# A change to a kernel

A Trainium2 kernel in Tile for eight cores. Each change is traced through the code before it is run; then its result is given, and at the end why.

## The inputs

From the reference program:

~~~python
kernel_name = 'mk_xattn_ffn_d1_seqx_r4_77a25b'
~~~

The reference program's inputs, by name, type and shape, before any split over the cores:

~~~text
x: bfloat16 [4, 1024, 256]
ctx_1024: bfloat16 [4, 154, 256]
L0_xattn_ln_m_g: bfloat16 [256]
L0_xattn_ln_m_b: bfloat16 [256]
L0_xattn_ln_l_g: bfloat16 [256]
L0_xattn_ln_l_b: bfloat16 [256]
L0_xattn_Wq: bfloat16 [256, 1024]
L0_xattn_Wkv: bfloat16 [256, 2048]
L0_xattn_Wout: bfloat16 [1024, 256]
L0_ffn_Wg: bfloat16 [256, 8]
L0_ffn_bg: bfloat16 [8]
L0_ffn_W1: bfloat16 [8, 256, 1024]
L0_ffn_b1: bfloat16 [8, 1024]
L0_ffn_W2: bfloat16 [8, 1024, 256]
L0_ffn_b2: bfloat16 [8, 256]
~~~

## The kernel

This version passes the check below.

~~~python
from concourse import mybir, bass
from concourse.replica_groups import get_cc_xor_peer_info
F32 = mybir.dt.float32
BF = mybir.dt.bfloat16
AF = mybir.ActivationFunctionType
ALU = mybir.AluOpType
AX = mybir.AxisListType
def input_shard_spec():
    return {
        "x": (("core_a", "core_b"), None, None),
        "ctx_1024": (("core_a", "core_b"), None, None),
        "L0_xattn_Wq": (None, "hbm"),
        "L0_xattn_Wout": ("hbm", None),
    }
def kernel(tc, ins, outs):
    nc = tc.nc
    out = outs[0][:, :, :].flatten_outer_dims()
    x, ctx = ins["x"], ins["ctx_1024"]
    KT_SIZES = [128] * 9 + [26]
    with (
        tc.sbuf_pool(name="const", bufs=1) as cp,
        tc.sbuf_pool(name="work", bufs=2) as wp,
        tc.sbuf_pool(name="pp", bufs=4) as ppool,
        tc.psum_pool(name="ps", bufs=2) as ps,
        tc.psum_pool(name="po", bufs=1) as po,
        tc.psum_pool(name="pg", bufs=2) as pg,
    ):
        pid = nc.sync.partition_id()
        h = pid % 2
        own0 = nc.sync.snap(h * 512)
        oth0 = nc.sync.snap(512 - h * 512)
        idn = cp.tile([128, 128], BF, name="idn")
        nc.gpsimd.memset(idn[:], 0.0)
        nc.gpsimd.affine_select(out=idn[:], in_=idn[:], pattern=[[-1, 128]], compare_op=ALU.not_equal, fill=1.0, base=0, channel_multiplier=1)
        xs = cp.tile([128, 8, 256], BF, name="xs")
        nc.sync.dma_start(out=xs[:, 0:4, :], in_=x[0, bass.ds(oth0, 512), :].rearrange("(t p) d -> p t d", p=128))
        nc.sync.dma_start(out=xs[:, 4:8, :], in_=x[0, bass.ds(own0, 512), :].rearrange("(t p) d -> p t d", p=128))
        cs = cp.tile([128, 2, 256], BF, name="cs")
        nc.scalar.dma_start(out=cs[:, 0, :], in_=ctx[0, 0:128, :])
        nc.scalar.dma_start(out=cs[0:26, 1, :], in_=ctx[0, 128:154, :])
        gb = cp.tile([128, 4, 2], BF, name="gb")
        for i, nm in enumerate(("ln_l_g", "ln_l_b", "ln_m_g", "ln_m_b")):
            nc.scalar.dma_start(out=gb[:, i, :], in_=ins["L0_xattn_" + nm].rearrange("(k p) -> p k", p=128))
        gbf = cp.tile([128, 4, 2], F32, name="gbf")
        nc.vector.tensor_copy(gbf[:], gb[:])
        wq = cp.tile([128, 2, 512], BF, name="wq")
        nc.scalar.dma_start(out=wq[:], in_=ins["L0_xattn_Wq"].rearrange("(k p) n -> p k n", p=128))
        wk = cp.tile([128, 2, 512], BF, name="wk")
        wv = cp.tile([128, 2, 512], BF, name="wv")
        wkv = ins["L0_xattn_Wkv"].rearrange("(k p) n -> p k n", p=128)
        nc.sync.dma_start(out=wk[:], in_=wkv[:, :, bass.ds(own0, 512)])
        nc.sync.dma_start(out=wv[:], in_=wkv[:, :, bass.ds(nc.sync.snap(own0 + 1024), 512)])
        wo = cp.tile([128, 4, 256], BF, name="wo")
        nc.sync.dma_start(out=wo[:], in_=ins["L0_xattn_Wout"].rearrange("(j p) n -> p j n", p=128))
        wg = cp.tile([128, 2, 8], BF, name="wg")
        nc.sync.dma_start(out=wg[:], in_=ins["L0_ffn_Wg"].rearrange("(k p) n -> p k n", p=128))
        bgr = cp.tile([1, 8], BF, name="bgr")
        nc.sync.dma_start(out=bgr[:], in_=ins["L0_ffn_bg"][None, :])
        b2 = cp.tile([8, 256], BF, name="b2")
        nc.sync.dma_start(out=b2[:], in_=ins["L0_ffn_b2"][:, :])
        b1 = cp.tile([128, 8, 8], BF, name="b1")
        nc.sync.dma_start(out=b1[:], in_=ins["L0_ffn_b1"].rearrange("e (c p) -> p e c", p=128))
        b1f = cp.tile([128, 8, 8], F32, name="b1f")
        w1 = cp.tile([128, 8, 2, 1024], BF, name="w1")
        w2 = cp.tile([128, 8, 8, 256], BF, name="w2")
        for e in range(8):
            nc.sync.dma_start(out=w1[:, e, :, :], in_=ins["L0_ffn_W1"][e].rearrange("(k p) n -> p k n", p=128))
            nc.sync.dma_start(out=w2[:, e, :, :], in_=ins["L0_ffn_W2"][e].rearrange("(k p) n -> p k n", p=128))
        nc.gpsimd.tensor_copy(b1f[:], b1[:])
        def stats(src, n, parts, nm):
            mv = cp.tile([128, n, 2], F32, name=nm)
            for t in range(n):
                p = parts[t]
                st = wp.tile([128, 6], F32, name="st")
                nc.vector.bn_stats(out=st[0:p, :], in_=src(t)[0:p])
                nc.vector.bn_aggr(out=mv[0:p, t, :], in_=st[0:p, :])
            return mv
        def rstd(mv, n, a, b, nm):
            sd = cp.tile([128, n], F32, name=nm + "s")
            r = cp.tile([128, n], F32, name=nm + "r")
            nc.vector.tensor_scalar(out=sd[:], in0=mv[:, :, 1], scalar1=a, scalar2=b, op0=ALU.mult, op1=ALU.add)
            nc.scalar.activation(sd[:], sd[:], AF.Sqrt)
            nc.vector.reciprocal(r[:], sd[:])
            return r
        EPS = 1e-5
        latT = cp.tile([128, 2, 1178], BF, name="latT")
        mvx = stats(lambda t: xs[:, t, :], 8, [128] * 8, "mvx")
        rx = rstd(mvx, 8, 1.0 + EPS, EPS * EPS, "rx")
        mvc = cp.tile([128, 2, 2], F32, name="mvc")
        nc.vector.memset(mvc[:], 1.0)
        for t, p in ((0, 128), (1, 26)):
            st = wp.tile([128, 6], F32, name="st")
            nc.vector.bn_stats(out=st[0:p, :], in_=cs[0:p, t, :])
            nc.vector.bn_aggr(out=mvc[0:p, t, :], in_=st[0:p, :])
        rc = rstd(mvc, 2, 1.0, EPS, "rc")
        xh = cp.tile([128, 8, 256], BF, name="xh")
        ch = cp.tile([128, 2, 256], BF, name="ch")
        for t in range(8):
            nc.vector.tensor_scalar(out=xh[:, t, :], in0=xs[:, t, :], scalar1=mvx[:, t, 0:1], scalar2=rx[:, t:t + 1], op0=ALU.subtract, op1=ALU.mult)
        for t, p in ((0, 128), (1, 26)):
            nc.vector.tensor_scalar(out=ch[0:p, t, :], in0=cs[0:p, t, :], scalar1=mvc[0:p, t, 0:1], scalar2=rc[0:p, t:t + 1], op0=ALU.subtract, op1=ALU.mult)
        for g in range(2):
            tp = pg.tile([128, 2, 512], BF, name="g")
            for k in range(2):
                for t in range(4):
                    nc.tensor.transpose(tp[:, k, t * 128:(t + 1) * 128], xh[:, g * 4 + t, k * 128:(k + 1) * 128], idn[:])
            for k in range(2):
                nc.vector.tensor_scalar(out=latT[:, k, g * 512:(g + 1) * 512], in0=tp[:, k, :], scalar1=gbf[:, 0, k:k + 1], scalar2=gbf[:, 1, k:k + 1], op0=ALU.mult, op1=ALU.add)
        tp = pg.tile([128, 2, 512], BF, name="g")
        for k in range(2):
            nc.tensor.transpose(tp[:, k, 0:128], ch[:, 0, k * 128:(k + 1) * 128], idn[:])
            nc.tensor.transpose(tp[:, k, 128:154], ch[0:26, 1, k * 128:(k + 1) * 128], idn[0:26, 0:26])
        for k in range(2):
            nc.vector.tensor_scalar(out=latT[:, k, 1024:1178], in0=tp[:, k, 0:154], scalar1=gbf[:, 2, k:k + 1], scalar2=gbf[:, 3, k:k + 1], op0=ALU.mult, op1=ALU.add)
        QT = [cp.tile([128, 1024], BF, name=f"QT{j}") for j in range(4)]
        KT = [cp.tile([128, 1178], BF, name=f"KT{j}") for j in range(4)]
        V = cp.tile([128, 10, 8, 65], BF, name="V")
        nc.gpsimd.memset(V[:, :, :, 64:65], 1.0)
        def proj(dst, w, j, c0, n):
            g = pg.tile([128, 512], F32, name="g")
            for k in range(2):
                nc.tensor.matmul(g[:, 0:n], w[:, k, j * 128:(j + 1) * 128], latT[:, k, c0:c0 + n], start=(k == 0), stop=(k == 1))
            nc.vector.tensor_copy(dst[:, c0:c0 + n], g[:, 0:n])
        def vproj(t):
            p = KT_SIZES[t]
            g = pg.tile([128, 512], F32, name="g")
            for k in range(2):
                nc.tensor.matmul(g[0:p, :], latT[:, k, t * 128:t * 128 + p], wv[:, k, :], start=(k == 0), stop=(k == 1))
            nc.vector.tensor_copy(V[0:p, t, :, 0:64], g[0:p, :].rearrange("p (a b) -> p a b", a=8))
        def kproj(j):
            proj(KT[j], wk, j, 0, 512)
            proj(KT[j], wk, j, 512, 512)
            proj(KT[j], wk, j, 1024, 154)
        kproj(0)
        proj(QT[0], wq, 0, 0, 512)
        OT = [cp.tile([128, 512], BF, name=f"OT{j}") for j in range(4)]
        def attn(b, j, mid):
            O = [po.tile([128, 4, 65], F32, name=f"O{i}") for i in range(2)]
            for t in range(10):
                p = KT_SIZES[t]
                S = ps.tile([128, 2, 512], F32, name="S")
                for i in range(2):
                    nc.tensor.matmul(S[0:p, i, :], KT[j][64 * i:64 * i + 64, t * 128:t * 128 + p], QT[j][64 * i:64 * i + 64, b * 512:(b + 1) * 512], start=True, stop=True)
                P = ppool.tile([128, 2, 512], BF, name="P")
                nc.scalar.activation(P[0:p], S[0:p], AF.Exp, scale=0.125)
                if b == 0 and j == 0:
                    vproj(t)
                for i in range(2):
                    for q in range(4):
                        nc.tensor.matmul(O[i][:, q, :], P[0:p, i, q * 128:(q + 1) * 128], V[0:p, t, 2 * j + i, :], start=(t == 0 and q == 0), stop=(t == 9 and q == 3), skip_group_check=True)
                if t in mid:
                    mid[t]()
            On = wp.tile([128, 4, 128], BF, name="On")
            for i in range(2):
                r = wp.tile([128, 4, 1], F32, name="rl")
                nc.vector.reciprocal(r[:], O[i][:, :, 64:65])
                nc.vector.tensor_tensor(On[:, :, i * 64:(i + 1) * 64], O[i][:, :, 0:64], r[:].to_broadcast([128, 4, 64]), op=ALU.mult)
            g = pg.tile([128, 512], BF, name="g")
            for q in range(4):
                nc.tensor.transpose(g[:, q * 128:(q + 1) * 128], On[:, q, :], idn[:])
            nc.vector.tensor_copy(OT[j][:], g[:])
        def wout(dst_fn):
            for hf in range(2):
                g = pg.tile([128, 2, 256], F32, name="g")
                for qq in range(2):
                    q = hf * 2 + qq
                    for j in range(4):
                        nc.tensor.matmul(g[:, qq, :], OT[j][:, q * 128:(q + 1) * 128], wo[:, j, :], start=(j == 0), stop=(j == 3))
                dst_fn(hf, g)
        send = cp.tile([128, 4, 256], BF, name="send")
        recv = cp.tile([128, 4, 256], BF, name="recv")
        for j in range(4):
            mid = {}
            if j < 3:
                mid[2] = lambda j=j: kproj(j + 1)
                mid[5] = lambda j=j: proj(QT[j + 1], wq, j + 1, 0, 512)
            attn(0, j, mid)
        wout(lambda hf, g: nc.vector.tensor_copy(send[:, hf * 2:hf * 2 + 2, :], g[:]))
        for j in range(4):
            proj(QT[j], wq, j, 512, 512)
        with tc.collective(replica_groups=[list(range(8))], shared_outs=[recv[:]], sems=1) as cc:
            for arm in tc.SwitchCoreId([mybir.EngineType.Pool]):
                to = get_cc_xor_peer_info(arm.logical, 1, node_id_4=arm.node_id_4)
                cc.remote_dma(recv[:], send[:], remote_sem=cc.sems[0], pid=to.peer_pid, routing_id=to.peer_routing_id, dma_engine_mask=to.peer_dma_mask)
                back = get_cc_xor_peer_info(arm.logical ^ 1, 1, node_id_4=arm.node_id_4)
                cc.wait_inc(cc.sems[0], back.peer_dma_mask.bit_count(), acquire=[recv[:]])
        for j in range(4):
            attn(1, j, {})
        x1 = cp.tile([128, 4, 256], F32, name="x1")
        xr = cp.tile([128, 4, 256], F32, name="xr")
        nc.gpsimd.tensor_tensor(xr[:], xs[:, 4:8, :], recv[:], op=ALU.add)
        wout(lambda hf, g: nc.vector.tensor_tensor(x1[:, hf * 2:hf * 2 + 2, :], g[:], xr[:, hf * 2:hf * 2 + 2, :], op=ALU.add))
        mv2 = stats(lambda t: x1[:, t, :], 4, [128] * 4, "mv2")
        r2 = rstd(mv2, 4, 1.0, EPS, "r2")
        xn = cp.tile([128, 4, 256], BF, name="xn")
        for t in range(4):
            nc.vector.tensor_scalar(out=xn[:, t, :], in0=x1[:, t, :], scalar1=mv2[:, t, 0:1], scalar2=r2[:, t:t + 1], op0=ALU.subtract, op1=ALU.mult)
        xnT = cp.tile([128, 2, 512], BF, name="xnT")
        for k in range(2):
            g = pg.tile([128, 512], BF, name="g")
            for t in range(4):
                nc.tensor.transpose(g[:, t * 128:(t + 1) * 128], xn[:, t, k * 128:(k + 1) * 128], idn[:])
            nc.vector.tensor_copy(xnT[:, k, :], g[:])
        ones = cp.tile([1, 128], BF, name="ones")
        nc.gpsimd.memset(ones[:], 1.0)
        lg = cp.tile([128, 4, 8], F32, name="lg")
        g = pg.tile([128, 4, 8], F32, name="g")
        for t in range(4):
            nc.tensor.matmul(g[:, t, :], ones[:], bgr[:], start=True, stop=False)
            for k in range(2):
                nc.tensor.matmul(g[:, t, :], xnT[:, k, t * 128:(t + 1) * 128], wg[:, k, :], start=False, stop=(k == 1))
        nc.vector.tensor_copy(lg[:], g[:])
        mx = cp.tile([128, 4, 1], F32, name="mx")
        nc.vector.reduce_max(mx[:], lg[:], axis=AX.X)
        nc.vector.tensor_tensor(lg[:], lg[:], mx[:].to_broadcast([128, 4, 8]), op=ALU.subtract)
        ex = cp.tile([128, 4, 8], F32, name="ex")
        nc.scalar.activation(ex[:], lg[:], AF.Exp)
        se = cp.tile([128, 4, 1], F32, name="se")
        nc.vector.reduce_sum(se[:], ex[:], axis=AX.X)
        wt = cp.tile([128, 4, 1], F32, name="wt")
        nc.vector.reciprocal(wt[:], se[:])
        pri = cp.tile([128, 4, 8], F32, name="pri")
        for e in range(8):
            nc.gpsimd.memset(pri[:, :, e:e + 1], float(8 - e))
        oh = cp.tile([128, 4, 8], F32, name="oh")
        nc.vector.tensor_scalar(out=oh[:], in0=lg[:], scalar1=0.0, scalar2=None, op0=ALU.is_ge)
        nc.vector.tensor_tensor(oh[:], oh[:], pri[:], op=ALU.mult)
        nc.vector.reduce_max(mx[:], oh[:], axis=AX.X)
        nc.vector.tensor_tensor(oh[:], oh[:], mx[:].to_broadcast([128, 4, 8]), op=ALU.is_equal)
        ohw = cp.tile([128, 4, 8], F32, name="ohw")
        nc.vector.tensor_tensor(ohw[:], oh[:], wt[:].to_broadcast([128, 4, 8]), op=ALU.mult)
        ohb = cp.tile([128, 4, 8], BF, name="ohb")
        nc.vector.tensor_copy(ohb[:], oh[:])
        g = pg.tile([8, 512], BF, name="g")
        for t in range(4):
            nc.tensor.transpose(g[0:8, t * 128:(t + 1) * 128], ohb[:, t, :], idn[:])
        ohT = cp.tile([8, 512], BF, name="ohT")
        nc.vector.tensor_copy(ohT[:], g[:])
        for hf in range(2):
            g = pg.tile([128, 2, 256], F32, name="g")
            for qq in range(2):
                q = hf * 2 + qq
                nc.tensor.matmul(g[:, qq, :], ohT[:, q * 128:(q + 1) * 128], b2[:], start=True, stop=True)
                nc.vector.scalar_tensor_tensor(out=x1[:, q, :], in0=g[:, qq, :], scalar=wt[:, q, :], in1=x1[:, q, :], op0=ALU.mult, op1=ALU.add)
        for e in range(8):
            hT = wp.tile([128, 8, 512], BF, name="hT")
            for c in range(8):
                g = pg.tile([128, 512], F32, name="g")
                for k in range(2):
                    nc.tensor.matmul(g[:], w1[:, e, k, c * 128:(c + 1) * 128], xnT[:, k, :], start=(k == 0), stop=(k == 1))
                nc.scalar.activation(hT[:, c, :], g[:], AF.Silu, bias=b1f[:, e, c:c + 1])
            for hf in range(2):
                y = ps.tile([128, 2, 256], F32, name="S")
                for qq in range(2):
                    q = hf * 2 + qq
                    for c in range(8):
                        nc.tensor.matmul(y[:, qq, :], hT[:, c, q * 128:(q + 1) * 128], w2[:, e, c, :], start=(c == 0), stop=(c == 7))
                    nc.vector.scalar_tensor_tensor(out=x1[:, q, :], in0=y[:, qq, :], scalar=ohw[:, q, e:e + 1], in1=x1[:, q, :], op0=ALU.mult, op1=ALU.add)
        fin = cp.tile([128, 4, 256], BF, name="fin")
        nc.vector.tensor_copy(fin[:], x1[:])
        allf = cp.tile([128, 8, 4, 256], BF, name="allf")
        with tc.collective(replica_groups=[list(range(8))], shared_outs=[allf[:]], sems=1, stream="gather") as cc:
            for arm in tc.SwitchCoreId([mybir.EngineType.Pool]):
                rank = arm.logical % 8
                if rank == 0:
                    cc.wait_entry_barrier(synchronizes=[allf[:]])
                    nc.gpsimd.tensor_copy(allf[:, 0], fin[:])
                    n = sum(get_cc_xor_peer_info(arm.logical + r, r, node_id_4=arm.node_id_4).peer_dma_mask.bit_count() for r in range(1, 8))
                    cc.wait_inc(cc.sems[0], n, acquire=[allf[:]])
                    for r in range(8):
                        nc.gpsimd.dma_start(out=out[r * 512:(r + 1) * 512, :].rearrange("(t p) d -> p t d", p=128), in_=allf[:, r])
                else:
                    to = get_cc_xor_peer_info(arm.logical, rank, node_id_4=arm.node_id_4)
                    cc.remote_dma(allf[:, rank], fin[:], remote_sem=cc.sems[0], pid=to.peer_pid, routing_id=to.peer_routing_id, dma_engine_mask=to.peer_dma_mask)
~~~

## The check

Each version is built for the chip and then run in the instruction-level simulator with its race detector on. The run must end, and the outputs must be finite and agree with the reference within bounds. A version can fail by a data race, a semaphore race, a deadlock, NaN or inf, wrong values, a read of memory that it has not written, or a refusal by the build. The simulator fills memory that was never written with NaN and refuses most reads of bytes that still belong to an earlier tile. Tile gives a tile its slot at its first write; tiles of one tag take their slots in the order in which the code first writes them, while other ready work may be reordered; a deadlock over slots is found when the kernel is built.

## Change 1, to the kernel above

~~~diff
--- before.py
+++ after.py
@@ -1,7 +1,9 @@
+from contextlib import ExitStack
 from concourse import mybir, bass
 from concourse.replica_groups import get_cc_xor_peer_info
 F32 = mybir.dt.float32
 BF = mybir.dt.bfloat16
+I32 = mybir.dt.int32
 AF = mybir.ActivationFunctionType
 ALU = mybir.AluOpType
 AX = mybir.AxisListType
@@ -21,10 +23,11 @@
         tc.sbuf_pool(name="const", bufs=1) as cp,
         tc.sbuf_pool(name="work", bufs=2) as wp,
         tc.sbuf_pool(name="pp", bufs=4) as ppool,
-        tc.psum_pool(name="ps", bufs=2) as ps,
-        tc.psum_pool(name="po", bufs=1) as po,
-        tc.psum_pool(name="pg", bufs=2) as pg,
+        ExitStack() as att,
     ):
+        ps = att.enter_context(tc.psum_pool(name="ps", bufs=2))
+        po = att.enter_context(tc.psum_pool(name="po", bufs=1))
+        pg = att.enter_context(tc.psum_pool(name="pg", bufs=2))
         pid = nc.sync.partition_id()
         h = pid % 2
         own0 = nc.sync.snap(h * 512)
@@ -56,8 +59,9 @@
         nc.sync.dma_start(out=wg[:], in_=ins["L0_ffn_Wg"].rearrange("(k p) n -> p k n", p=128))
         bgr = cp.tile([1, 8], BF, name="bgr")
         nc.sync.dma_start(out=bgr[:], in_=ins["L0_ffn_bg"][None, :])
-        b2 = cp.tile([8, 256], BF, name="b2")
-        nc.sync.dma_start(out=b2[:], in_=ins["L0_ffn_b2"][:, :])
+        b2 = cp.tile([128, 8, 2], BF, name="b2")
+        nc.sync.dma_start(out=b2[:], in_=ins["L0_ffn_b2"].rearrange("e (c p) -> p e c", p=128))
+        b2f = cp.tile([128, 8, 2], F32, name="b2f")
         b1 = cp.tile([128, 8, 8], BF, name="b1")
         nc.sync.dma_start(out=b1[:], in_=ins["L0_ffn_b1"].rearrange("e (c p) -> p e c", p=128))
         b1f = cp.tile([128, 8, 8], F32, name="b1f")
@@ -67,6 +71,21 @@
             nc.sync.dma_start(out=w1[:, e, :, :], in_=ins["L0_ffn_W1"][e].rearrange("(k p) n -> p k n", p=128))
             nc.sync.dma_start(out=w2[:, e, :, :], in_=ins["L0_ffn_W2"][e].rearrange("(k p) n -> p k n", p=128))
         nc.gpsimd.tensor_copy(b1f[:], b1[:])
+        nc.gpsimd.tensor_copy(b2f[:], b2[:])
+        pri = cp.tile([128, 4, 8], F32, name="pri")
+        for e in range(8):
+            nc.gpsimd.memset(pri[:, :, e:e + 1], float(8 - e))
+        onb = cp.tile([128, 128], BF, name="onb")
+        nc.gpsimd.memset(onb[:], 1.0)
+        tri = cp.tile([128, 128], BF, name="tri")
+        nc.gpsimd.memset(tri[:], 1.0)
+        nc.gpsimd.affine_select(out=tri[:], in_=tri[:], pattern=[[1, 128]], compare_op=ALU.is_gt, fill=0.0, base=0, channel_multiplier=-1)
+        ioi = cp.tile([128, 512], I32, name="ioi")
+        nc.gpsimd.iota(ioi[:], pattern=[[1, 512]], base=0, channel_multiplier=0)
+        iof = cp.tile([128, 512], F32, name="iof")
+        nc.gpsimd.tensor_copy(iof[:], ioi[:])
+        xsT = cp.tile([128, 2, 1024], BF, name="xsT")
+        nc.gpsimd.memset(xsT[:, :, 512:1024], 0.0)
         def stats(src, n, parts, nm):
             mv = cp.tile([128, n, 2], F32, name=nm)
             for t in range(n):
@@ -219,43 +238,84 @@
         nc.vector.reduce_sum(se[:], ex[:], axis=AX.X)
         wt = cp.tile([128, 4, 1], F32, name="wt")
         nc.vector.reciprocal(wt[:], se[:])
-        pri = cp.tile([128, 4, 8], F32, name="pri")
-        for e in range(8):
-            nc.gpsimd.memset(pri[:, :, e:e + 1], float(8 - e))
         oh = cp.tile([128, 4, 8], F32, name="oh")
         nc.vector.tensor_scalar(out=oh[:], in0=lg[:], scalar1=0.0, scalar2=None, op0=ALU.is_ge)
         nc.vector.tensor_tensor(oh[:], oh[:], pri[:], op=ALU.mult)
         nc.vector.reduce_max(mx[:], oh[:], axis=AX.X)
-        nc.vector.tensor_tensor(oh[:], oh[:], mx[:].to_broadcast([128, 4, 8]), op=ALU.is_equal)
-        ohw = cp.tile([128, 4, 8], F32, name="ohw")
-        nc.vector.tensor_tensor(ohw[:], oh[:], wt[:].to_broadcast([128, 4, 8]), op=ALU.mult)
-        ohb = cp.tile([128, 4, 8], BF, name="ohb")
-        nc.vector.tensor_copy(ohb[:], oh[:])
-        g = pg.tile([8, 512], BF, name="g")
-        for t in range(4):
-            nc.tensor.transpose(g[0:8, t * 128:(t + 1) * 128], ohb[:, t, :], idn[:])
-        ohT = cp.tile([8, 512], BF, name="ohT")
-        nc.vector.tensor_copy(ohT[:], g[:])
-        for hf in range(2):
-            g = pg.tile([128, 2, 256], F32, name="g")
-            for qq in range(2):
-                q = hf * 2 + qq
-                nc.tensor.matmul(g[:, qq, :], ohT[:, q * 128:(q + 1) * 128], b2[:], start=True, stop=True)
-                nc.vector.scalar_tensor_tensor(out=x1[:, q, :], in0=g[:, qq, :], scalar=wt[:, q, :], in1=x1[:, q, :], op0=ALU.mult, op1=ALU.add)
+        ohl = cp.tile([128, 4, 2, 8], BF, name="ohl")
+        nc.vector.tensor_tensor(ohl[:, :, 0, :], pri[:], mx[:].to_broadcast([128, 4, 8]), op=ALU.is_equal)
+        nc.vector.tensor_tensor(ohl[:, :, 1, :], pri[:], mx[:].to_broadcast([128, 4, 8]), op=ALU.is_lt)
+        cnt = pg.tile([1, 16], F32, name="g")
+        for t in range(4):
+            nc.tensor.matmul(cnt[:], onb[:, 0:1], ohl[:, t, :, :].rearrange("p a b -> p (a b)"), start=(t == 0), stop=(t == 3))
+        cum = pg.tile([128, 4, 8], F32, name="g")
+        nc.tensor.matmul(cum[:], tri[:], ohl[:, :, 0, :], start=True, stop=False, skip_group_check=True)
+        for t in range(3):
+            for u in range(t + 1, 4):
+                nc.tensor.matmul(cum[:, u, :], onb[:], ohl[:, t, 0, :], start=False, stop=False, skip_group_check=True)
+        for t in range(4):
+            for u in range(4):
+                nc.tensor.matmul(cum[:, u, :], onb[:], ohl[:, t, 1, :], start=False, stop=(t == 3 and u == 3), skip_group_check=True)
+        ci = cp.tile([1, 16], I32, name="ci")
+        nc.vector.tensor_scalar(out=ci[:, 0:8], in0=cnt[:, 0:8], scalar1=1.0, scalar2=None, op0=ALU.max)
+        nc.vector.tensor_copy(ci[:, 8:16], cnt[:, 8:16])
+        PE, ACT, DVE = mybir.EngineType.PE, mybir.EngineType.Activation, mybir.EngineType.DVE
+        _, n_pe = nc.values_load_multi_w_load_instructions(ci[0:1, 0:8], engines=[PE], min_val=1, max_val=512)
+        _, n_act = nc.values_load_multi_w_load_instructions(ci[0:1, 0:8], engines=[ACT], min_val=1, max_val=512)
+        cs2 = cp.tile([128, 4, 8], F32, name="cs2")
+        nc.vector.tensor_tensor(cs2[:], ohl[:, :, 0, :], cum[:], op=ALU.mult)
+        pos = cp.tile([128, 4, 1], F32, name="pos")
+        nc.vector.reduce_sum(pos[:], cs2[:], axis=AX.X)
+        G = cp.tile([128, 4, 512], BF, name="G")
+        for t in range(4):
+            nc.vector.tensor_scalar(out=G[:, t, :], in0=iof[:], scalar1=pos[:, t, :], scalar2=None, op0=ALU.is_equal)
+        for k in range(2):
+            g = pg.tile([128, 512], F32, name="g")
+            for t in range(4):
+                nc.tensor.matmul(g[:], xn[:, t, k * 128:(k + 1) * 128], G[:, t, :], start=(t == 0), stop=(t == 3))
+            nc.vector.tensor_copy(xsT[:, k, 0:512], g[:])
+        _, s_dve = nc.values_load_multi_w_load_instructions(ci[0:1, 8:16], engines=[DVE], min_val=0, max_val=512)
+        att.close()
+        hp = att.enter_context(tc.psum_pool(name="hp", bufs=4))
+        yp = att.enter_context(tc.psum_pool(name="yp", bufs=2))
+        yT = cp.tile([128, 2, 1024], BF, name="yT")
+        GT = cp.tile([128, 4, 512], BF, name="GT")
         for e in range(8):
+            xe = wp.tile([128, 2, 512], BF, name="xe")
+            nc.vector.tensor_copy(xe[:], xsT[:, :, bass.ds(s_dve[e], 512)])
+            rp = nc.tensor.shape_register(e % 4)
+            nc.tensor.move_shape([rp], [[(1, n_pe[e])]])
+            ra = nc.scalar.shape_register(e % 4)
+            nc.scalar.move_shape([ra], [[(1, n_act[e])]])
             hT = wp.tile([128, 8, 512], BF, name="hT")
             for c in range(8):
-                g = pg.tile([128, 512], F32, name="g")
+                g = hp.tile([128, 512], F32, name="h")
                 for k in range(2):
-                    nc.tensor.matmul(g[:], w1[:, e, k, c * 128:(c + 1) * 128], xnT[:, k, :], start=(k == 0), stop=(k == 1))
-                nc.scalar.activation(hT[:, c, :], g[:], AF.Silu, bias=b1f[:, e, c:c + 1])
-            for hf in range(2):
-                y = ps.tile([128, 2, 256], F32, name="S")
-                for qq in range(2):
-                    q = hf * 2 + qq
-                    for c in range(8):
-                        nc.tensor.matmul(y[:, qq, :], hT[:, c, q * 128:(q + 1) * 128], w2[:, e, c, :], start=(c == 0), stop=(c == 7))
-                    nc.vector.scalar_tensor_tensor(out=x1[:, q, :], in0=y[:, qq, :], scalar=ohw[:, q, e:e + 1], in1=x1[:, q, :], op0=ALU.mult, op1=ALU.add)
+                    nc.tensor.matmul(g[:].shape_from_register(rp), w1[:, e, k, c * 128:(c + 1) * 128], xe[:, k, :].shape_from_register(rp), start=(k == 0), stop=(k == 1))
+                nc.scalar.activation(hT[:, c, :].shape_from_register(ra), g[:].shape_from_register(ra), AF.Silu, bias=b1f[:, e, c:c + 1])
+            for k in range(2):
+                y = yp.tile([128, 512], F32, name=f"y{k}")
+                for c in range(8):
+                    nc.tensor.matmul(y[:].shape_from_register(rp), w2[:, e, c, k * 128:(k + 1) * 128], hT[:, c, :].shape_from_register(rp), start=(c == 0), stop=(c == 7))
+                nc.vector.tensor_scalar(out=yT[:, k, bass.ds(s_dve[e], 512)], in0=y[:], scalar1=b2f[:, e, k:k + 1], scalar2=None, op0=ALU.add)
+            if e < 4:
+                g = hp.tile([128, 512], BF, name="h")
+                for t in range(4):
+                    nc.tensor.transpose(g[:, t * 128:(t + 1) * 128], G[:, t, e * 128:(e + 1) * 128], idn[:])
+                nc.vector.tensor_copy(GT[:, e, :], g[:])
+        ys = cp.tile([128, 4, 256], BF, name="ys")
+        for hf in range(2):
+            g = hp.tile([128, 2, 2, 128], BF, name="h")
+            for q in range(2):
+                for k in range(2):
+                    c0 = (hf * 2 + q) * 128
+                    nc.tensor.transpose(g[:, q, k, :], yT[:, k, c0:c0 + 128], idn[:])
+            nc.vector.tensor_copy(ys[:, hf * 2:hf * 2 + 2, :], g[:].rearrange("p a b c -> p a (b c)"))
+        for t in range(4):
+            g = hp.tile([128, 256], F32, name="h")
+            for q in range(4):
+                nc.tensor.matmul(g[:], GT[:, q, t * 128:(t + 1) * 128], ys[:, q, :], start=(q == 0), stop=(q == 3))
+            nc.vector.scalar_tensor_tensor(out=x1[:, t, :], in0=g[:], scalar=wt[:, t, :], in1=x1[:, t, :], op0=ALU.mult, op1=ALU.add)
         fin = cp.tile([128, 4, 256], BF, name="fin")
         nc.vector.tensor_copy(fin[:], x1[:])
         allf = cp.tile([128, 8, 4, 256], BF, name="allf")
~~~

### Trace

1. Hunks in order.
 - Imports: `ExitStack` and `I32`.
 - Pools: `ps`, `po`, `pg` move into the stack `att`; bank counts unchanged.
 - `b2` becomes [128, 8, 2], plus `b2f`.
 - New constants: `pri` (moved up), `onb`, `tri`, `ioi`, `iof`, `xsT` [128, 2, 1024].
 - Router: `ohl`, `cnt`, `cum`, `ci`, register loads, `pos`, `G`, and the gather into `xsT`. `ohw`, `ohb`, `ohT` and the b2 matmul go.
 - `att.close()`, then PSUM pools `hp` (tag h, 4 bufs) and `yp` (tags y0 and y1, 2 bufs).
 - Expert loop: `xe`, shape registers, `y`, `yT`, `GT`; afterwards `ys` and the scatter matmuls into `x1`.

2. PSUM space. Old: S takes 2 x 2 banks, O0 and O1 take 2, g takes 2, total 8. New: h takes 4 x 1, y0 takes 2, y1 takes 2, total 8. Each h tile is at most 2048 bytes: [128, 512] F32 is 2048, and [128, 2, 2, 128] BF is 1024. It fits exactly, after the old pools are closed.

3. SBUF space per partition, padded to 32 bytes.
 - idn 256, xs 4096, cs 1024, gb and gbf 64, wq/wk/wv/wo 8192: 13632.
 - wg, bgr, b2, b2f, b1, b1f 544: 14176. w1 and w2 65536: 79712.
 - pri, onb, tri 640; ioi and iof 4096; xsT 4096: 88544.
 - mvx, rx, mvc, rc tiles 224; xh and ch 5120; latT 4736; QT 8192; KT 9472; V 10400; OT 4096: 130784.
 - send and recv 4096; x1 and xr 8192; mv2 and r2 tiles 96; xn and xnT 4096; ones 256: 147520.
 - Router smalls 832; G, yT, GT 12288; ys and fin 4096; allf 16384: 181120.
 - work: 2 x (st 32 + On 1024 + rl 32 + xe 2048 + hT 8192) = 22656. pp: 8192.
 - Total 211968 bytes. The Trainium skill's SBUF page gives about 208 KiB usable, which is 212992. The sum leaves about 900 bytes, so it fits, barely.

4. Routing arithmetic. `oh` holds pri at the maximal logits, so `mx` is the priority of the first maximal expert. `is_equal(pri, mx)` is a one-hot, and `is_lt(pri, mx)` marks experts after the chosen one. Summed over tokens, the latter gives each expert's start offset. `tri` keeps 1 where i - p > 0, which is an exclusive prefix. For chunk u, `cum` gets the prefix inside the chunk, totals of chunks t < u, and all offsets. So `pos` is a permutation of 0..511. The first `cum` matmul has start=True over all 32 columns, and the others accumulate into columns already set; no later start falls in that bank before the read. Counts up to 512 are exact in F32. Nothing wrong here.

5. Gather. `G[:, t, :]` is one-hot over slots. The matmul of `xn` (stationary, 128 columns) with `G[:, t, :]` (512 columns) gives normalised tokens, transposed and sorted. Columns 0:512 of `xsT` are written by it, and 512:1024 by `memset(xsT[:, :, 512:1024], 0.0)`. For s = 512 at most, `bass.ds(s_dve[e], 512)` ends at 1024. In bounds and fully written.

6. Engine legality. The Gpsimd work added is only on SBUF: iota, memset, affine_select, copies. `cnt` is read by the vector engine from PSUM with one PSUM operand. The `cs2` product has `ohl` in SBUF and `cum` in PSUM. `b2f` and `pos` scalars are F32 [128, 1]. Transposes write BF to BF tiles in even contiguous runs. The internals of `values_load_multi_w_load_instructions` and `move_shape` are not printed; bounds 1..512 match the `max` with 1.0 on counts.

7. Expert loop, e = 0. Suppose n = 64 and s = 0. `xe` copies 512 columns. Each h matmul writes and reads `shape_from_register(rp)`, 64 columns. The activation reads and writes 64 columns through `ra`, holding the same count. So hT columns 64..511 stay unwritten; are they read? The second matmul takes `hT[:, c, :].shape_from_register(rp)`, 64 columns only. That closes hT and g.

8. Now y. `nc.tensor.matmul(y[:].shape_from_register(rp), ...)` writes columns 0..63 of a fresh y0 tile. Then `nc.vector.tensor_scalar(out=yT[:, k, bass.ds(s_dve[e], 512)], in0=y[:], ...)` reads all 512 columns. Who writes columns 64..511 of this tile? No memset of y exists, and no other matmul targets it. start=True does not help: the Trainium skill's PSUM page says it clears bits, not data, leaving unwritten bytes as they were.

9. What those bytes hold. All eight banks served S, O or g earlier, so the leftovers belong to tiles of closed pools. O tiles span 4 x 65 x 4 = 1040 bytes, so the rest of their banks may never have been written at all. Either way, the tile y0 did not write what it reads. The full-width read is escaped only if n = 512 for the very first expert, and later experts would then have n = 1 and read 511 unwritten columns. Thus the fault is met on every routing.

10. Would the values matter? At e = 1 the write starts at s1 = n0 and overwrites the surplus of e = 0. For e = 7 the surplus lands at column 512 and beyond, and `ys` reads only `c0` up to 511. A count of 0 uses n = 1, and its column is overwritten by the next nonempty expert or lands past 511. So arithmetically the surplus vanishes, which closes wrong values, but the read itself still occurs in the check.

11. Remaining places. GT transposes G[:, t, 128e:128e+128] into [slot, token], for e = 0..3. The final matmul contracts slots and multiplies by wt, and b2f is already added before gating. `yT[:, k, 0:512]` is covered. Later yp slots at e = 2 reuse slot 0, again with partial writes.

12. Weighing: the SBUF margin of under 1 KiB and the unseen register helpers leave some chance of a build refusal. The certain fault on printed lines is the full read `in0=y[:]` of a tile written for only n columns. The forecast is a refused read of unwritten or earlier-tile PSUM bytes at the first expert.

Verdict before the run: it reads memory that it has not written, or goes out of bounds (chance of passing: 9 in 100).

### Result

The version read memory that it had not written, or went out of bounds.

~~~text
concourse.bass_interp.WorkerFailure: Worker process crashed during simulation: 1 (exit code 1), 2 (exit code 1), 3 (exit code 1), 4 (exit code 1), 5 (exit code 1), 6 (exit code 1), 7 (exit code 1), 8 (exit code 1)
Worker 1 raised RuntimeError: Attempt to read data for psum tensor y0_3035 (id: 157) accessed memory that's potentially conflicting with
- O0_2474 (line 157, id: 127)
(The other workers' errors are in this exception's `raised`, and on stderr.)
~~~

## Trying a fix

Step 8 found this: `y0_3035` is the `y{k}` tile for k = 0, read whole through `in0=y[:]`, and `O0_2474` formerly owned its unwritten columns. Zeroing `y` before its matmuls supplies all 512 columns for both k, without relying on a register-shaped read.

~~~diff
--- before.py
+++ after.py
@@ -296,4 +296,5 @@
             for k in range(2):
                 y = yp.tile([128, 512], F32, name=f"y{k}")
+                nc.vector.memset(y[:], 0.0)
                 for c in range(8):
                     nc.tensor.matmul(y[:].shape_from_register(rp), w2[:, e, c, k * 128:(k + 1) * 128], hT[:, c, :].shape_from_register(rp), start=(c == 0), stop=(c == 7))
~~~

The memset becomes the first write of every `y` slot and claims the full 2048-byte bank. The matmul with start=True then overwrites the leading n columns, and the rest stay 0, so the surplus in `yT` is only the bias and is overwritten or lies past column 511. No space is added. The remaining risk is a fault hidden behind the first expert, chiefly the reuse of shape registers from e = 4 and the numeric bounds, which no run has reached yet. Chance of passing: 84 in 100.

The patched version passed the check.

The run confirms that a whole-tile write of `y` before the matmuls lets the check pass; the shape registers reused from e = 4 pass too. The patched version was not run on a chip. It removes the refused read, at the price of 16 vector memsets that the matmuls wait for; no output depends on the zeros. In the try, "formerly owned its unwritten columns" is too wide: an `O0` tile fills 260 of the 512 columns. Its "only the bias" leaves out an expert with a count of 0, whose n = 1 also puts one computed column into `yT`; that column too is overwritten or lies past column 511. No other place needs mending.

## Why change 1 failed

The deciding rule is the check's own: most reads of bytes that still belong to an earlier tile are refused, this vector read of `y` among them, whether or not the values are used later. The Trainium skill's PSUM page adds that a start clears written-bits over the bank, not data, so `start=(c == 0)` gives the remaining columns no new contents.

On a chip the surplus would be stale but unused: each next nonempty expert's 512-wide write starts where the previous count ends, and `ys` reads only columns below 512. No result there depends on it (not run), so only the checker objects. The passing kernel wrote each whole `y[:, qq, :]` before reading it.

The trace in hindsight. The forecast was right. Step 8 decided it, by setting the register-limited matmul write against `in0=y[:]`; step 10 rightly kept it apart from wrong values. Step 8's "No memset of y exists" holds, and it names what the patched version supplies. Step 9's "All eight banks served S, O or g earlier" also holds. Step 11 is loose in one place: `wt` is applied by the vector instruction after the final matmul, not by the matmul. Step 6 left the register-load helpers unseen, and step 12 kept a doubt about a build refusal; the first run reached simulation, which settles space and build, and the patched version passed with the helpers unchanged. The message names `O0`, the earlier-tile branch of step 9, not never-written bytes.

To carry over. When a matmul's output is narrowed by a shape register, check that every later read of that PSUM tile stays within the columns so written, or that the other columns it reads are written by another instruction first, especially after pools are closed and their banks reused.
